# A change to a kernel

A Trainium2 kernel in Tile for eight cores. Each change is traced through the code before it is run; then its result is given, and at the end why.

## The reference

~~~python
import numpy as np
import jax
import jax.numpy as jnp
def _softmax(x, axis=-1):
    return jax.nn.softmax(x, axis=axis)
def _gelu(x):
    return jax.nn.gelu(x, approximate=True)
def _silu(x):
    return jax.nn.silu(x)
def _sigmoid(x):
    return jax.nn.sigmoid(x)
def _layernorm(x, axis=-1, eps=1e-05):
    m = jnp.mean(x, axis=axis, keepdims=True)
    v = jnp.var(x, axis=axis, keepdims=True)
    return (x - m) / jnp.sqrt(v + eps)
def _scatter_add(tgt, idx, src, axis=0):
    return tgt.at[idx].add(src)
def _segment_sum(src, seg, n):
    return jax.ops.segment_sum(src, seg, n)
kernel_name = 'mk_xattn_seq_d1_seqx_r8_3158ad'
def setup_float32(seed: int=0):
    np.random.seed(seed)
    _w = jnp.asarray
    def _rec_inputs():
        import jax
        import jax.numpy as jnp
        _rk = jax.random.key(0)
        x = -0.000719 + 1.001 * jax.random.normal(jax.random.fold_in(_rk, 1), (16, 128, 160), jnp.float32)
        _lenS = 128 - jax.random.randint(jax.random.fold_in(_rk, 7), (16,), 0, max(1, 128 // 4) + 1, jnp.int32)
        _lenS2 = 128 - jax.random.randint(jax.random.fold_in(_rk, 8), (16,), 0, max(1, 128 // 4) + 1, jnp.int32)
        _ctx_2048P = jax.random.normal(jax.random.fold_in(_rk, 11), (16, 16, 256), jnp.float32)
        _ctx_2048c = jax.random.dirichlet(jax.random.fold_in(_rk, 511), 0.3 * jnp.ones((16,), jnp.float32), (16, 128))
        _ctx_2048t = jnp.einsum('bsk,bkd->bsd', _ctx_2048c, _ctx_2048P)
        _ctx_2048t = _ctx_2048t * jax.lax.rsqrt(jnp.mean(jnp.square(_ctx_2048t)) + 1e-12) * 0.953939
        ctx_2048 = 0.00257118 + 0.99863 * (_ctx_2048t + 0.3 * jax.random.normal(jax.random.fold_in(_rk, 611), (16, 128, 256), jnp.float32))
        fside_S_0 = jax.random.uniform(jax.random.fold_in(_rk, 12), (128,), jnp.float32, 0.0, 0.999706)
        return (x, ctx_2048, fside_S_0)
    x, ctx_2048, fside_S_0 = _rec_inputs()
    def _L0_xattn_setup():
        import jax, jax.numpy as jnp
        import numpy as np
        HEADS = 20
        NUM_TOKENS = 4
        IP_SCALE = 1.0
        SEM_SCALE = 0.5
        RESCALE = 1.0
        EPS = 1e-12
        def _l2norm(x, axis=-1):
            n = jnp.sqrt(jnp.sum(x * x, axis=axis, keepdims=True))
            return x / jnp.maximum(n, EPS)
        key = jax.random.key(0)
        ks = jax.random.split(key, 10)
        B, S, C = (2, 128, 160)
        T, E = (81, 256)
        inp = {'hidden_states': jax.random.normal(ks[0], (B, S, C), jnp.float32), 'encoder_hidden_states': jax.random.normal(ks[1], (B, T, E), jnp.float32), 'spatial_mask': jax.random.uniform(ks[2], (S,), jnp.float32), 'W_q': jax.random.normal(ks[3], (C, C), jnp.float32) * C ** (-0.5), 'W_k': jax.random.normal(ks[4], (E, C), jnp.float32) * E ** (-0.5), 'W_v': jax.random.normal(ks[5], (E, C), jnp.float32) * E ** (-0.5), 'W_k_ip': jax.random.normal(ks[6], (E, C), jnp.float32) * E ** (-0.5), 'W_v_ip': jax.random.normal(ks[7], (E, C), jnp.float32) * E ** (-0.5), 'W_out': jax.random.normal(ks[8], (C, C), jnp.float32) * C ** (-0.5), 'b_out': jnp.zeros((C,), jnp.float32)}
        return inp
    _L0_xattn_all = _L0_xattn_setup()
    _L0_xattn_in = {k: v for k, v in _L0_xattn_all.items() if k in ('W_q', 'W_k', 'W_v', 'W_k_ip', 'W_v_ip', 'W_out', 'b_out')}
    del _L0_xattn_all
    return {'x': x, 'ctx_2048': ctx_2048, 'fside_S_0': fside_S_0, 'L0_xattn_W_q': _L0_xattn_in['W_q'], 'L0_xattn_W_k': _L0_xattn_in['W_k'], 'L0_xattn_W_v': _L0_xattn_in['W_v'], 'L0_xattn_W_k_ip': _L0_xattn_in['W_k_ip'], 'L0_xattn_W_v_ip': _L0_xattn_in['W_v_ip'], 'L0_xattn_W_out': _L0_xattn_in['W_out'], 'L0_xattn_b_out': _L0_xattn_in['b_out']}
def reference_float32(x, ctx_2048, fside_S_0, L0_xattn_W_q, L0_xattn_W_k, L0_xattn_W_v, L0_xattn_W_k_ip, L0_xattn_W_v_ip, L0_xattn_W_out, L0_xattn_b_out):
    import jax
    import jax.numpy as jnp
    def _L0_xattn_ref(hidden_states, encoder_hidden_states, spatial_mask, W_q, W_k, W_v, W_k_ip, W_v_ip, W_out, b_out):
        import jax, jax.numpy as jnp
        import numpy as np
        HEADS = 20
        NUM_TOKENS = 4
        IP_SCALE = 1.0
        SEM_SCALE = 0.5
        RESCALE = 1.0
        EPS = 1e-12
        def _l2norm(x, axis=-1):
            n = jnp.sqrt(jnp.sum(x * x, axis=axis, keepdims=True))
            return x / jnp.maximum(n, EPS)
        B, S, C = hidden_states.shape
        H = HEADS
        Dh = C // H
        attn_scale = Dh ** (-0.5)
        residual = hidden_states
        text_ehs = encoder_hidden_states[:, :-NUM_TOKENS]
        ip_ehs = encoder_hidden_states[:, -NUM_TOKENS:]
        def heads(x):
            return x.reshape(B, -1, H, Dh).transpose(0, 2, 1, 3)
        q = heads(hidden_states @ W_q)
        k_t = heads(text_ehs @ W_k)
        v_t = heads(text_ehs @ W_v)
        scores_t = jnp.einsum('bhsd,bhtd->bhst', q, k_t) * attn_scale
        probs_t = jax.nn.softmax(scores_t, axis=-1)
        text_out = jnp.einsum('bhst,bhtd->bhsd', probs_t, v_t)
        text_out = text_out.transpose(0, 2, 1, 3).reshape(B, S, C)
        k_ip = heads(ip_ehs @ W_k_ip)
        v_ip = heads(ip_ehs @ W_v_ip)
        attn_scores = jnp.einsum('bhsd,bhnd->bhsn', q, k_ip) * attn_scale
        qsem = jnp.einsum('bhst,bte->bhse', probs_t, text_ehs)
        qsem = _l2norm(qsem)
        ip_n = _l2norm(ip_ehs)
        sem = jnp.einsum('bhse,bne->bhsn', qsem, ip_n)
        sem = jax.lax.stop_gradient(sem)
        fused = attn_scores + SEM_SCALE * sem
        probs_ip = jax.nn.softmax(fused, axis=-1)
        probs_ip = probs_ip * spatial_mask[None, None, :, None]
        ip_out = jnp.einsum('bhsn,bhnd->bhsd', probs_ip, v_ip)
        ip_out = ip_out.transpose(0, 2, 1, 3).reshape(B, S, C)
        out = text_out + IP_SCALE * ip_out
        out = out @ W_out + b_out
        out = out + residual
        return out / RESCALE
    x = _L0_xattn_ref(x, ctx_2048, fside_S_0, L0_xattn_W_q, L0_xattn_W_k, L0_xattn_W_v, L0_xattn_W_k_ip, L0_xattn_W_v_ip, L0_xattn_W_out, L0_xattn_b_out)
    return x
_drawn_inputs = setup_float32
def setup_float32(seed=0):
    import zlib
    import numpy as np
    out = dict(_drawn_inputs(seed))
    spreads = {'L0_xattn_b_out': (0.0, 0.1)}
    factors = {}
    for name, (base, spread) in spreads.items():
        noise = np.random.default_rng([zlib.crc32(name.encode()), seed]).standard_normal(out[name].shape)
        drawn = base * np.exp(spread * noise) if base else spread * noise
        out[name] = jnp.asarray(drawn.astype(out[name].dtype))
    for name, factor in factors.items():
        out[name] = (out[name] * factor).astype(out[name].dtype)
    return out
def setup_inputs():
    return {k: jnp.asarray(v).astype(jnp.bfloat16) for k, v in setup_float32(0).items()}
def reference(**inputs):
    out = reference_float32(**{k: v.astype(jnp.float32) for k, v in inputs.items()})
    return jax.tree.map(lambda v: v.astype(jnp.bfloat16), out)
~~~

## The kernel

This version passes the check below.

~~~python
import numpy as np
import ml_dtypes
from concourse import mybir
from concourse.libnrt import PhysicalAddress, get_dma_mask_from_physical, logical_to_physical_core_id
DT = mybir.dt.bfloat16
F32 = mybir.dt.float32
ACT = mybir.ActivationFunctionType
ALU = mybir.AluOpType
AX = mybir.AxisListType
B, S, C, H, D, E, T, N = 2, 128, 160, 20, 8, 256, 124, 4
SC = float(D) ** -0.5
EPS = 1e-12
EPS2 = 1e-24
LSC = 2.0 ** 40
RSC = 2.0 ** 20
def input_shard_spec():
    core = ("core_a", "core_b", "hbm")
    return {"x": (core, None, None), "ctx_2048": (core, None, None)}
def _consts():
    p = np.arange(128)
    mask4 = ((p[:, None] // D) % 4 == np.arange(4)[None, :]).astype(float)
    head = (p[:, None] // 4 == np.arange(H)[None, :]).astype(float)
    sel = (p[:, None] - T == np.arange(N)[None, :]).astype(float)
    one = (p[:, None] < T).astype(float)
    return np.concatenate([mask4, head, one, sel], 1).astype(ml_dtypes.bfloat16)
def kernel(tc, ins, outs):
    nc = tc.nc
    out = outs[0]
    cnp = _consts()
    consts = nc.inline_tensor(cnp, name="consts")
    PE, DVE, AE, POOL = (mybir.EngineType.PE, mybir.EngineType.DVE, mybir.EngineType.Activation, mybir.EngineType.Pool)
    with (
        tc.sbuf_pool(name="sb", bufs=1) as sb,
        tc.sbuf_pool(name="wk", bufs=2) as wk,
        tc.psum_pool(name="ps", bufs=1) as ps,
        tc.manual_schedule(engines={PE, DVE, AE, POOL}),
    ):
        cst = sb.tile([128, cnp.shape[1]], DT, name="cst")
        x2 = sb.tile([128, 2, C], DT, name="x2")
        ctx_sb = sb.tile([128, B, E], DT, name="ctx_sb")
        wq = sb.tile([80, 2, C], DT, name="wq")
        wo = sb.tile([80, 2, C], DT, name="wo")
        wk_ = sb.tile([128, 2, C], DT, name="wk_")
        wv = sb.tile([128, 2, C], DT, name="wv")
        wki = sb.tile([128, 2, C], DT, name="wki")
        wvi = sb.tile([128, 2, C], DT, name="wvi")
        bias = sb.tile([1, C], DT, name="bias")
        smask = sb.tile([128, 1], DT, name="smask")
        idb = sb.tile([128, 128], DT, name="idb")
        ones = sb.tile([128, 512], DT, name="ones")
        warm = sb.tile([128, 256], DT, name="warm")
        R = sb.tile([128, B, H, 17], DT, name="R")
        every = sb.tile([128, 8, 2 * C], DT, name="every")
        w2 = lambda a: a.rearrange("(p j) c -> p j c", j=2)
        nc.sync.dma_start(out=x2[:], in_=ins["x"].rearrange("b (s j) c -> (b s) j c", j=2))
        nc.sync.dma_start(out=ctx_sb[:], in_=ins["ctx_2048"].rearrange("b s c -> s b c"))
        nc.sync.dma_start(out=wq[:], in_=w2(ins["L0_xattn_W_q"]))
        nc.sync.dma_start(out=wk_[:], in_=w2(ins["L0_xattn_W_k"]))
        nc.sync.dma_start(out=wki[:], in_=w2(ins["L0_xattn_W_k_ip"]))
        nc.sync.dma_start(out=wv[:], in_=w2(ins["L0_xattn_W_v"]))
        nc.sync.dma_start(out=wvi[:], in_=w2(ins["L0_xattn_W_v_ip"]))
        nc.sync.dma_start(out=wo[:], in_=w2(ins["L0_xattn_W_out"]))
        nc.scalar.preload_act_table_set("natural_log_exp_and_others")
        nc.gpsimd.memset(idb[:], 0.0)
        nc.gpsimd.affine_select(idb[:], idb[:], [[-1, 128]], ALU.not_equal, 1.0, base=0, channel_multiplier=1)
        nc.gpsimd.dma_start(out=cst[:], in_=consts[:, :])
        for j in range(2):
            nc.gpsimd.dma_start(out=smask[64 * j:64 * j + 64, :], in_=ins["fside_S_0"].rearrange("(s j o) -> j s o", j=2, o=1)[j])
        nc.gpsimd.dma_start(out=bias[:], in_=ins["L0_xattn_b_out"].rearrange("(o c) -> o c", o=1))
        ident = idb[:]
        mask4 = cst[:, 0:4]
        head = cst[0:80, 4:24]
        onesel = cst[:, 24:29]
        nc.vector.memset(warm[:], 0.0)
        nc.vector.memset(ones[:], 1.0)
        nc.vector.memset(R[:], 0.0)
        RF = R[:].rearrange("p b h c -> p (b h) c")
        def ptile(tag, shape=(128, 512), dt=F32, bufs=1, name=None):
            return ps.tile(list(shape), dt, name=name or tag, tag=tag, bufs=bufs)
        yt = lambda name, **k: ptile("y", bufs=2, name=name, **k)
        st = lambda name: ptile("s2", (128, 2, 512), bufs=2, name=name)
        wps = st("wps")
        def dummy(n, w=128):
            for _ in range(n):
                nc.tensor.matmul(wps[:, 0, 0:w], warm[:, 0:128], warm[:, 0:w], start=True, stop=True)
        dummy(8, 256)
        pX = ptile("pv0", (80, 2, 2, 128), DT, name="pX")
        for jc in range(2):
            for j in range(2):
                nc.tensor.transpose(pX[:, jc, j, :], x2[:, j, jc::2], ident)
        xT = sb.tile([80, 2, 2, 128], DT, name="xT")
        nc.vector.tensor_copy(xT[:], pX[:])
        pT0 = ptile("pv1", (128, 2, 128), DT, name="pT0")
        pT1 = yt("pT1", shape=(128, 2, 128), dt=DT)
        for j in range(2):
            nc.tensor.transpose(pT0[:, j, :], ctx_sb[:, 0, j::2], ident)
        for j in range(2):
            nc.tensor.transpose(pT1[:, j, :], ctx_sb[:, 1, j::2], ident)
        ctxT = sb.tile([128, B, 2, 128], DT, name="ctxT")
        nc.vector.tensor_copy(ctxT[:, 0], pT0[:])
        nc.scalar.copy(ctxT[:, 1], pT1[:])
        sq = sb.tile([128, 2, B, N], DT, name="sq")
        ipT = ctxT[:, :, :, T:128].rearrange("p b j n -> p j b n")
        nc.scalar.activation(sq[:], ipT, ACT.Square)
        dummy(2)
        xs = lambda jc, b: xT[:, jc, :, 64 * b:64 * b + 64]
        pq0 = yt("pq0")
        for j in range(2):
            nc.tensor.matmul(pq0[:, 0:128], wq[:, j, 0:128], xs(j, 0), start=j == 0, stop=j == 1)
        qA = [sb.tile([128, 4, 128], DT, name=f"qA{b}") for b in range(B)]
        qB = sb.tile([64, 4, 128], DT, name="qB")
        qs = sb.tile([128, 2, 128], DT, name="qs")
        m4 = lambda n: mask4[0:n].unsqueeze(2).to_broadcast([n, 4, 128])
        nc.vector.tensor_tensor(qA[0][:], pq0[:, 0:128].unsqueeze(1).to_broadcast([128, 4, 128]), m4(128), ALU.mult)
        kA = sb.tile([128, B, 128], DT, name="kA")
        kB = sb.tile([64, 128], DT, name="kB")
        pk0 = ptile("pv0", name="pk0")
        for w, lo, hi in ((wk_, 0, T), (wki, T, 128)):
            for j in range(2):
                nc.tensor.matmul(pk0[:, lo:hi], w[:, j, 0:128], ctxT[:, 0, j, lo:hi], start=j == 0, stop=j == 1)
        nc.scalar.copy(kA[:, 0], pk0[:, 0:128])
        dummy(1)
        pq1 = ptile("pv1", name="pq1")
        for b in range(B):
            for j in range(2):
                nc.tensor.matmul(pq1[32 * b:32 * b + 32, 128:256], wq[:, j, 128:160], xs(j, b), start=j == 0, stop=j == 1)
        for j in range(2):
            nc.tensor.matmul(pq1[:, 0:128], wq[:, j, 0:128], xs(j, 1), start=j == 0, stop=j == 1)
        pi = pq1
        piv = pi[:, 256:264].rearrange("p (b n) -> p b n", b=B)
        for j in range(2):
            nc.tensor.matmul(piv, ones[:, 0:128], sq[:, j], start=j == 0, stop=j == 1)
        nc.scalar.copy(qs[0:64, 1], pq1[0:64, 128:256])
        nc.scalar.copy(qs[:, 0], pq1[:, 0:128])
        nc.gpsimd.tensor_tensor(qB[:], qs[0:64, 1].unsqueeze(1).to_broadcast([64, 4, 128]), m4(64), ALU.mult)
        nc.gpsimd.tensor_tensor(qA[1][:], qs[:, 0].unsqueeze(1).to_broadcast([128, 4, 128]), m4(128), ALU.mult)
        nc.gpsimd.tensor_copy(RF[:, :, 12:17], onesel.unsqueeze(1).to_broadcast([128, B * H, 5]))
        nc.gpsimd.memset(every[:], 0.0)
        rip = sb.tile([128, B, N], F32, name="rip")
        nc.vector.tensor_scalar(rip[:], piv, EPS2, None, ALU.max)
        G = [sb.tile([128, 128], DT, name=f"G{b}") for b in range(B)]
        gv = [None, None]
        def g_mm(b):
            gv[b] = yt("gv")
            for j in range(2):
                nc.tensor.matmul(gv[b][:, C:C + 128], ctxT[:, b, j, :], ctxT[:, b, j, :], start=j == 0, stop=j == 1)
        def v_mm(b):
            for j in range(2):
                nc.tensor.matmul(gv[b][:, 0:C], ctxT[:, b, j, :], wv[:, j, :], start=j == 0, stop=j == 1)
        def v_evac(b):
            nc.vector.tensor_copy(R[0:T, b, :, 0:8], gv[b][0:T, 0:C].rearrange("p (h d) -> p h d", h=H))
            nc.vector.scalar_tensor_tensor(R[0:T, b, :, 8:12], gv[b][0:T, C + T:C + 128].unsqueeze(1).to_broadcast([T, H, N]), RSC,
                                           rip[0:T, b].unsqueeze(1).to_broadcast([T, H, N]), ALU.mult, ALU.mult)
        eT = [sb.tile([128, H, 128], DT, name=f"eT{b}") for b in range(B)]
        pr = [sb.tile([128, H, 128], DT, name=f"pr{b}") for b in range(B)]
        res = sb.tile([128, 2, C], DT, name="res")
        resf = res[:].rearrange("p j c -> p (j c)")
        seq = [(0, 0), (0, 1), (0, 2), (0, 3), (0, 4), (1, 4), (1, 0), (1, 1), (1, 2), (1, 3)]
        s2 = {}
        def emit_s(u):
            t = st("s2")
            s2[u] = t
            for i, (b, g) in enumerate(seq[2 * u:2 * u + 2]):
                r = slice(32 * g, 32 * g + 32) if g < 4 else slice(32 * b, 32 * b + 32)
                kg = kA[r, b, :] if g < 4 else kB[r, :]
                qg = qA[b][r] if g < 4 else qB[r]
                nc.tensor.matmul(t[:, i], kg, qg.rearrange("p i s -> p (i s)"), start=True, stop=True)
        def emit_exp(u, split=False):
            (b0, g0), (b1, g1) = seq[2 * u:2 * u + 2]
            t = s2[u]
            if b0 == b1 and not split:
                nc.scalar.activation(eT[b0][:, 4 * g0:4 * g0 + 8].rearrange("p h s -> p (h s)"), t[:].rearrange("p u s -> p (u s)"), ACT.Exp, scale=SC)
            else:
                for i, (b, g) in enumerate(seq[2 * u:2 * u + 2]):
                    nc.scalar.activation(eT[b][:, 4 * g:4 * g + 4].rearrange("p h s -> p (h s)"), t[:, i], ACT.Exp, scale=SC)
        emit_s(0)
        emit_s(1)
        nc.scalar.activation(rip[:], rip[:], ACT.Ln, scale=LSC)
        nc.scalar.activation(rip[:], rip[:], ACT.Exp, scale=-0.5)
        g_mm(0)
        emit_exp(0, True)
        pk1 = ptile("pv0", name="pk1")
        for w, lo, hi in ((wk_, 0, T), (wki, T, 128)):
            for b in range(B):
                for j in range(2):
                    nc.tensor.matmul(pk1[32 * b:32 * b + 32, 128 + lo:128 + hi], w[:, j, 128:160], ctxT[:, b, j, lo:hi], start=j == 0, stop=j == 1)
        for w, lo, hi in ((wk_, 0, T), (wki, T, 128)):
            for j in range(2):
                nc.tensor.matmul(pk1[:, lo:hi], w[:, j, 0:128], ctxT[:, 1, j, lo:hi], start=j == 0, stop=j == 1)
        nc.vector.tensor_copy(kB[:], pk1[0:64, 128:256])
        nc.vector.tensor_copy(kA[:, 1], pk1[:, 0:128])
        v_mm(0)
        nc.vector.tensor_copy(G[0][:], gv[0][:, C:C + 128])
        v_evac(0)
        g_mm(1)
        v_mm(1)
        emit_exp(1)
        nc.vector.tensor_copy(G[1][:], gv[1][:, C:C + 128])
        v_evac(1)
        pvt = [ptile(f"pv{b}", name=f"pvt{b}") for b in range(B)]
        ov = [pvt[b][:, 0:H * 17].rearrange("p (h c) -> p h c", h=H) for b in range(B)]
        nn = [pvt[b][:, 340:340 + H] for b in range(B)]
        ys = {}
        def emit_y(i):
            b, g = seq[i]
            y = yt("y", shape=(128, 4, 128))
            ys[i] = y
            nc.tensor.matmul(y[0:T], G[b][0:T, 0:T], eT[b][0:T, 4 * g:4 * g + 4], start=True, stop=True)
        def emit_pv(i):
            b, g = seq[i]
            for h in range(4 * g, 4 * g + 4):
                nc.tensor.matmul(ov[b][:, h], eT[b][:, h], R[:, b, h], start=True, stop=True)
        def emit_mul(i, pool=False):
            b, g = seq[i]
            hs = slice(4 * g, 4 * g + 4)
            if pool:
                ye = wk.tile([128, 4, 128], DT, name="ye")
                nc.scalar.copy(ye[0:T], ys[i][0:T])
                nc.gpsimd.tensor_tensor(pr[b][0:T, hs], ye[0:T], eT[b][0:T, hs], ALU.mult)
            else:
                nc.vector.tensor_tensor(pr[b][0:T, hs], ys[i][0:T], eT[b][0:T, hs], ALU.mult)
        def emit_nn(i):
            b, g = seq[i]
            for h in range(4 * g, 4 * g + 4):
                nc.tensor.matmul(nn[b][:, h:h + 1], pr[b][0:T, h], ones[0:T, 0:1], start=True, stop=True)
        U = sb.tile([80, B, C], DT, name="U")
        vip = sb.tile([80, 2, B, N], DT, name="vip")
        vbd = sb.tile([80, 2, B, H, N], DT, name="vbd")
        def emit_u1():
            pvi = yt("pvi")
            pviv = pvi[0:80, 0:16].rearrange("p (i b n) -> p i b n", i=2, b=B)
            for i in range(2):
                for j in range(2):
                    nc.tensor.matmul(pviv[:, i], wvi[:, j, i::2], ctxT[:, :, j, T:128], start=j == 0, stop=j == 1)
            nc.vector.tensor_copy(vip[:], pviv)
            for i in range(2):
                nc.gpsimd.tensor_tensor(vbd[:, i], vip[:, i].unsqueeze(2).to_broadcast([80, B, H, N]),
                                        head.unsqueeze(1).unsqueeze(3).to_broadcast([80, B, H, N]), ALU.mult)
        def emit_u2():
            pu = yt("pu")
            for b in range(B):
                for i in range(2):
                    nc.tensor.matmul(pu[0:80, b * C:b * C + C], vbd[:, i, b].rearrange("p h n -> p (h n)"), wo[:, i, :], start=i == 0, stop=i == 1)
            nc.scalar.copy(U[:].rearrange("p b c -> p (b c)"), pu[0:80, 0:B * C])
        tl = [dict(), dict()]
        def wt(b, name, shape, dt=F32):
            t = wk.tile(shape, dt, name=name)
            tl[b][name] = t
            return t
        def tail_a(b):
            rz = wt(b, "rz", [128, H])
            nc.vector.reciprocal(rz[:], ov[b][:, :, 12])
            on = wt(b, "on", [128, H * D], DT)
            nc.vector.tensor_tensor(on[:].rearrange("p (h c) -> p h c", h=H), ov[b][:, :, 0:8], rz[:].unsqueeze(2).to_broadcast([128, H, 8]), ALU.mult)
        def tail_t(b):
            po = yt("po", shape=(80, 2, 128), dt=DT)
            on = tl[b]["on"]
            for j in range(2):
                nc.tensor.transpose(po[:, j], on[:, j::2], ident)
            oT = wt(b, "oT", [80, 2, 128], DT)
            nc.scalar.copy(oT[:], po[:])
        def tail_x(b):
            lx = wt(b, "lx", [128, H])
            nc.scalar.activation(lx[:], nn[b], ACT.Ln)
            rn = wt(b, "rn", [128, H])
            nc.scalar.activation(rn[:], lx[:], ACT.Exp, scale=-0.5)
        def tail_c(b):
            c = wt(b, "c", [128, H, N])
            nc.vector.tensor_tensor(c[:], ov[b][:, :, 8:12], tl[b]["rn"][:].unsqueeze(2).to_broadcast([128, H, N]), ALU.mult)
            f = wt(b, "f", [128, H, N])
            nc.scalar.activation(f[:], c[:], ACT.Exp, scale=0.5)
        def tail_w0(b):
            w0 = wt(b, "w0", [128, H, N])
            nc.vector.tensor_tensor(w0[:], tl[b]["f"][:], ov[b][:, :, 13:17], ALU.mult)
        def tail_zs(b):
            zs = wt(b, "zs", [128, H])
            nc.vector.reduce_sum(zs[:], tl[b]["w0"][:], axis=AX.X)
        def tail_rzs(b):
            rzs = wt(b, "rzs", [128, H])
            nc.vector.reciprocal(rzs[:], tl[b]["zs"][:])
        def tail_w(b):
            w = wt(b, "w", [128, H, N], DT)
            nc.vector.scalar_tensor_tensor(w[:], tl[b]["w0"][:], smask[:], tl[b]["rzs"][:].unsqueeze(2).to_broadcast([128, H, N]), ALU.mult, ALU.mult)
        def tail_f1(b):
            pb = slice(64 * b, 64 * b + 64)
            pf = st("pf")
            tl[b]["pf"] = pf
            for j in range(2):
                cs = slice(64 * j, 64 * j + 64)
                nc.tensor.matmul(pf[pb, j, 0:C], ident[:, pb], x2[:, j, :], start=True, stop=False)
                nc.tensor.matmul(pf[pb, j, 0:C], ones[0:1, 0:64], bias[:], start=False, stop=False)
                for i in range(2):
                    nc.tensor.matmul(pf[pb, j, 0:C], tl[b]["oT"][:, i, cs], wo[:, i], start=False, stop=False)
        def tail_f2(b):
            pw = yt("pw", shape=(80, 128), dt=DT)
            nc.tensor.transpose(pw[:], tl[b]["w"][:].rearrange("p h n -> p (h n)"), ident)
            wT = wt(b, "wT", [80, 128], DT)
            nc.vector.tensor_copy(wT[:], pw[:])
            pb = slice(64 * b, 64 * b + 64)
            pf = tl[b]["pf"]
            for j in range(2):
                nc.tensor.matmul(pf[pb, j, 0:C], wT[:, 64 * j:64 * j + 64], U[:, b], start=False, stop=True)
            if b == 0:
                nc.vector.tensor_copy(res[pb], pf[pb, :, 0:C])
            else:
                nc.scalar.copy(res[pb], pf[pb, :, 0:C])
        outv = out.rearrange("(r b) (s j) c -> b s r (j c)", r=8, j=2)
        def send(cc, b):
            pb = slice(64 * b, 64 * b + 64)
            recv = cc.sems[b]
            nc.sync.dma_start(out=outv[b][:, 0], in_=resf[pb])
            for arm in tc.SwitchCoreId([mybir.EngineType.Pool], n=128):
                r = arm.logical % 8
                root = logical_to_physical_core_id(arm.logical - r, 0, trn_type="TRN2")
                if r == 0:
                    if b == 0:
                        cc.wait_entry_barrier(synchronizes=[every[:]])
                    n = sum(bin(get_dma_mask_from_physical(logical_to_physical_core_id(arm.logical + k, 0, trn_type="TRN2"), root)).count("1") for k in range(1, 8))
                    cc.wait_inc(recv, n, acquire=[every[pb]])
                else:
                    pa = PhysicalAddress.from_phys(root)
                    cc.remote_dma(every[pb, r], resf[pb], remote_sem=recv, pid=pa.pnc, routing_id=pa.rid,
                                  dma_engine_mask=get_dma_mask_from_physical(arm.pa.phys, root))
            nc.sync.dma_start(out=outv[b][:, 1:8], in_=every[pb, 1:8])
        with tc.collective(replica_groups=[list(range(8))], shared_outs=[every[:]], sems=2) as cc:
            emit_y(0)
            emit_s(2)
            emit_y(1)
            emit_mul(0)
            emit_mul(1)
            emit_pv(0)
            emit_pv(1)
            emit_exp(2)
            emit_nn(0)
            emit_y(2)
            emit_s(3)
            emit_mul(2, True)
            emit_exp(3)
            emit_nn(1)
            emit_y(3)
            emit_mul(3)
            emit_pv(2)
            emit_pv(3)
            emit_y(4)
            emit_mul(4)
            emit_pv(4)
            emit_s(4)
            emit_nn(3)
            emit_u1()
            emit_y(5)
            emit_pv(5)
            emit_mul(5, True)
            emit_exp(4, True)
            emit_nn(2)
            emit_nn(4)
            emit_y(6)
            emit_mul(6)
            emit_pv(6)
            tail_a(0)
            emit_u2()
            emit_y(7)
            emit_mul(7)
            emit_pv(7)
            emit_nn(5)
            emit_nn(6)
            tail_x(0)
            emit_y(8)
            emit_mul(8)
            emit_pv(8)
            emit_nn(7)
            tail_t(0)
            emit_y(9)
            emit_mul(9)
            emit_pv(9)
            emit_nn(8)
            tail_c(0)
            emit_nn(9)
            tail_f1(0)
            tail_x(1)
            tail_a(1)
            tail_w0(0)
            tail_zs(0)
            tail_t(1)
            tail_c(1)
            tail_f1(1)
            tail_rzs(0)
            tail_w(0)
            tail_w0(1)
            tail_zs(1)
            tail_f2(0)
            tail_rzs(1)
            tail_w(1)
            tail_f2(1)
            send(cc, 0)
            send(cc, 1)
~~~

## The check

Each version is built for the chip and then run in the instruction-level simulator with its race detector on. The run must end, and the outputs must be finite and agree with the reference within bounds. A version can fail by a data race, a semaphore race, a deadlock, NaN or inf, wrong values, a read of memory that it has not written, or a refusal by the build. The simulator fills memory that was never written with NaN and refuses most reads of bytes that still belong to an earlier tile. Tile gives a tile its slot at its first write; tiles of one tag take their slots in the order in which the code first writes them, while other ready work may be reordered; a deadlock over slots is found when the kernel is built.

## Change 1, to the kernel above

~~~diff
--- before.py
+++ after.py
@@ -39,12 +39,12 @@
         x2 = sb.tile([128, 2, C], DT, name="x2")
         ctx_sb = sb.tile([128, B, E], DT, name="ctx_sb")
         wq = sb.tile([80, 2, C], DT, name="wq")
-        wo = sb.tile([80, 2, C], DT, name="wo")
+        wo = sb.tile([81, 2, C], DT, name="wo")
         wk_ = sb.tile([128, 2, C], DT, name="wk_")
         wv = sb.tile([128, 2, C], DT, name="wv")
         wki = sb.tile([128, 2, C], DT, name="wki")
         wvi = sb.tile([128, 2, C], DT, name="wvi")
-        bias = sb.tile([1, C], DT, name="bias")
+        oT = [sb.tile([81, 2, 128], DT, name=f"oT{b}") for b in range(B)]
         smask = sb.tile([128, 1], DT, name="smask")
         idb = sb.tile([128, 128], DT, name="idb")
         ones = sb.tile([128, 512], DT, name="ones")
@@ -52,6 +52,7 @@
         R = sb.tile([128, B, H, 17], DT, name="R")
         every = sb.tile([128, 8, 2 * C], DT, name="every")
         w2 = lambda a: a.rearrange("(p j) c -> p j c", j=2)
+        nc.vector.memset(wo[64:81, 1, :], 0.0)
         nc.sync.dma_start(out=x2[:], in_=ins["x"].rearrange("b (s j) c -> (b s) j c", j=2))
         nc.sync.dma_start(out=ctx_sb[:], in_=ins["ctx_2048"].rearrange("b s c -> s b c"))
         nc.sync.dma_start(out=wq[:], in_=w2(ins["L0_xattn_W_q"]))
@@ -59,31 +60,36 @@
         nc.sync.dma_start(out=wki[:], in_=w2(ins["L0_xattn_W_k_ip"]))
         nc.sync.dma_start(out=wv[:], in_=w2(ins["L0_xattn_W_v"]))
         nc.sync.dma_start(out=wvi[:], in_=w2(ins["L0_xattn_W_v_ip"]))
-        nc.sync.dma_start(out=wo[:], in_=w2(ins["L0_xattn_W_out"]))
+        nc.sync.dma_start(out=wo[0:80], in_=w2(ins["L0_xattn_W_out"]))
         nc.scalar.preload_act_table_set("natural_log_exp_and_others")
         nc.gpsimd.memset(idb[:], 0.0)
+        nc.vector.memset(warm[:], 0.0)
         nc.gpsimd.affine_select(idb[:], idb[:], [[-1, 128]], ALU.not_equal, 1.0, base=0, channel_multiplier=1)
         nc.gpsimd.dma_start(out=cst[:], in_=consts[:, :])
         for j in range(2):
             nc.gpsimd.dma_start(out=smask[64 * j:64 * j + 64, :], in_=ins["fside_S_0"].rearrange("(s j o) -> j s o", j=2, o=1)[j])
-        nc.gpsimd.dma_start(out=bias[:], in_=ins["L0_xattn_b_out"].rearrange("(o c) -> o c", o=1))
+        nc.gpsimd.dma_start(out=wo[80:81, 0, :], in_=ins["L0_xattn_b_out"].rearrange("(o c) -> o c", o=1))
         ident = idb[:]
         mask4 = cst[:, 0:4]
         head = cst[0:80, 4:24]
         onesel = cst[:, 24:29]
-        nc.vector.memset(warm[:], 0.0)
         nc.vector.memset(ones[:], 1.0)
         nc.vector.memset(R[:], 0.0)
+        for b in range(B):
+            nc.vector.memset(oT[b][64:81], 1.0)
         RF = R[:].rearrange("p b h c -> p (b h) c")
         def ptile(tag, shape=(128, 512), dt=F32, bufs=1, name=None):
             return ps.tile(list(shape), dt, name=name or tag, tag=tag, bufs=bufs)
-        yt = lambda name, **k: ptile("y", bufs=2, name=name, **k)
-        st = lambda name: ptile("s2", (128, 2, 512), bufs=2, name=name)
+        yt = lambda name, **k: ptile("y", bufs=3, name=name, **k)
+        st = lambda name, **k: ptile("s", bufs=3, name=name, **k)
         wps = st("wps")
-        def dummy(n, w=128):
+        def dummy(n, w=128, ap=None):
+            ap = wps[:] if ap is None else ap
             for _ in range(n):
-                nc.tensor.matmul(wps[:, 0, 0:w], warm[:, 0:128], warm[:, 0:w], start=True, stop=True)
-        dummy(8, 256)
+                nc.tensor.matmul(ap[:, 0:w], warm[:, 0:128], warm[:, 0:w], start=True, stop=True)
+        dummy(7, 256)
+        nc.gpsimd.tensor_copy(RF[:, :, 12:17], onesel.unsqueeze(1).to_broadcast([128, B * H, 5]))
+        nc.gpsimd.memset(every[:], 0.0)
         pX = ptile("pv0", (80, 2, 2, 128), DT, name="pX")
         for jc in range(2):
             for j in range(2):
@@ -102,84 +108,65 @@
         sq = sb.tile([128, 2, B, N], DT, name="sq")
         ipT = ctxT[:, :, :, T:128].rearrange("p b j n -> p j b n")
         nc.scalar.activation(sq[:], ipT, ACT.Square)
-        dummy(2)
+        dummy(1)
         xs = lambda jc, b: xT[:, jc, :, 64 * b:64 * b + 64]
-        pq0 = yt("pq0")
-        for j in range(2):
-            nc.tensor.matmul(pq0[:, 0:128], wq[:, j, 0:128], xs(j, 0), start=j == 0, stop=j == 1)
         qA = [sb.tile([128, 4, 128], DT, name=f"qA{b}") for b in range(B)]
         qB = sb.tile([64, 4, 128], DT, name="qB")
         qs = sb.tile([128, 2, 128], DT, name="qs")
-        m4 = lambda n: mask4[0:n].unsqueeze(2).to_broadcast([n, 4, 128])
-        nc.vector.tensor_tensor(qA[0][:], pq0[:, 0:128].unsqueeze(1).to_broadcast([128, 4, 128]), m4(128), ALU.mult)
         kA = sb.tile([128, B, 128], DT, name="kA")
         kB = sb.tile([64, 128], DT, name="kB")
+        G = sb.tile([128, B, 128], DT, name="G")
+        rip = sb.tile([128, B, N], F32, name="rip")
+        m4 = lambda n: mask4[0:n].unsqueeze(2).to_broadcast([n, 4, 128])
+        pq0 = yt("pq0")
+        for j in range(2):
+            nc.tensor.matmul(pq0[:, 0:128], wq[:, j, 0:128], xs(j, 0), start=j == 0, stop=j == 1)
+        nc.vector.tensor_tensor(qA[0][:], pq0[:, 0:128].unsqueeze(1).to_broadcast([128, 4, 128]), m4(128), ALU.mult)
         pk0 = ptile("pv0", name="pk0")
         for w, lo, hi in ((wk_, 0, T), (wki, T, 128)):
             for j in range(2):
                 nc.tensor.matmul(pk0[:, lo:hi], w[:, j, 0:128], ctxT[:, 0, j, lo:hi], start=j == 0, stop=j == 1)
         nc.scalar.copy(kA[:, 0], pk0[:, 0:128])
-        dummy(1)
+        gg = yt("gg", shape=(128, B, 128))
+        for b in range(B):
+            for j in range(2):
+                nc.tensor.matmul(gg[:, b], ctxT[:, b, j, :], ctxT[:, b, j, :], start=j == 0, stop=j == 1)
+        nc.scalar.copy(G[:], gg[:])
         pq1 = ptile("pv1", name="pq1")
-        for b in range(B):
-            for j in range(2):
-                nc.tensor.matmul(pq1[32 * b:32 * b + 32, 128:256], wq[:, j, 128:160], xs(j, b), start=j == 0, stop=j == 1)
         for j in range(2):
             nc.tensor.matmul(pq1[:, 0:128], wq[:, j, 0:128], xs(j, 1), start=j == 0, stop=j == 1)
-        pi = pq1
-        piv = pi[:, 256:264].rearrange("p (b n) -> p b n", b=B)
-        for j in range(2):
-            nc.tensor.matmul(piv, ones[:, 0:128], sq[:, j], start=j == 0, stop=j == 1)
-        nc.scalar.copy(qs[0:64, 1], pq1[0:64, 128:256])
-        nc.scalar.copy(qs[:, 0], pq1[:, 0:128])
-        nc.gpsimd.tensor_tensor(qB[:], qs[0:64, 1].unsqueeze(1).to_broadcast([64, 4, 128]), m4(64), ALU.mult)
-        nc.gpsimd.tensor_tensor(qA[1][:], qs[:, 0].unsqueeze(1).to_broadcast([128, 4, 128]), m4(128), ALU.mult)
-        nc.gpsimd.tensor_copy(RF[:, :, 12:17], onesel.unsqueeze(1).to_broadcast([128, B * H, 5]))
-        nc.gpsimd.memset(every[:], 0.0)
-        rip = sb.tile([128, B, N], F32, name="rip")
-        nc.vector.tensor_scalar(rip[:], piv, EPS2, None, ALU.max)
-        G = [sb.tile([128, 128], DT, name=f"G{b}") for b in range(B)]
-        gv = [None, None]
-        def g_mm(b):
-            gv[b] = yt("gv")
-            for j in range(2):
-                nc.tensor.matmul(gv[b][:, C:C + 128], ctxT[:, b, j, :], ctxT[:, b, j, :], start=j == 0, stop=j == 1)
-        def v_mm(b):
-            for j in range(2):
-                nc.tensor.matmul(gv[b][:, 0:C], ctxT[:, b, j, :], wv[:, j, :], start=j == 0, stop=j == 1)
-        def v_evac(b):
-            nc.vector.tensor_copy(R[0:T, b, :, 0:8], gv[b][0:T, 0:C].rearrange("p (h d) -> p h d", h=H))
-            nc.vector.scalar_tensor_tensor(R[0:T, b, :, 8:12], gv[b][0:T, C + T:C + 128].unsqueeze(1).to_broadcast([T, H, N]), RSC,
-                                           rip[0:T, b].unsqueeze(1).to_broadcast([T, H, N]), ALU.mult, ALU.mult)
+        nc.vector.tensor_copy(qs[:, 0], pq1[:, 0:128])
         eT = [sb.tile([128, H, 128], DT, name=f"eT{b}") for b in range(B)]
         pr = [sb.tile([128, H, 128], DT, name=f"pr{b}") for b in range(B)]
         res = sb.tile([128, 2, C], DT, name="res")
         resf = res[:].rearrange("p j c -> p (j c)")
         seq = [(0, 0), (0, 1), (0, 2), (0, 3), (0, 4), (1, 4), (1, 0), (1, 1), (1, 2), (1, 3)]
         s2 = {}
-        def emit_s(u):
-            t = st("s2")
-            s2[u] = t
-            for i, (b, g) in enumerate(seq[2 * u:2 * u + 2]):
-                r = slice(32 * g, 32 * g + 32) if g < 4 else slice(32 * b, 32 * b + 32)
-                kg = kA[r, b, :] if g < 4 else kB[r, :]
-                qg = qA[b][r] if g < 4 else qB[r]
-                nc.tensor.matmul(t[:, i], kg, qg.rearrange("p i s -> p (i s)"), start=True, stop=True)
-        def emit_exp(u, split=False):
-            (b0, g0), (b1, g1) = seq[2 * u:2 * u + 2]
-            t = s2[u]
-            if b0 == b1 and not split:
-                nc.scalar.activation(eT[b0][:, 4 * g0:4 * g0 + 8].rearrange("p h s -> p (h s)"), t[:].rearrange("p u s -> p (u s)"), ACT.Exp, scale=SC)
-            else:
-                for i, (b, g) in enumerate(seq[2 * u:2 * u + 2]):
-                    nc.scalar.activation(eT[b][:, 4 * g:4 * g + 4].rearrange("p h s -> p (h s)"), t[:, i], ACT.Exp, scale=SC)
-        emit_s(0)
-        emit_s(1)
-        nc.scalar.activation(rip[:], rip[:], ACT.Ln, scale=LSC)
-        nc.scalar.activation(rip[:], rip[:], ACT.Exp, scale=-0.5)
-        g_mm(0)
-        emit_exp(0, True)
-        pk1 = ptile("pv0", name="pk1")
+        def emit_s(i):
+            b, g = seq[i]
+            s2[i] = st("s")
+            r = slice(32 * g, 32 * g + 32) if g < 4 else slice(32 * b, 32 * b + 32)
+            kg = kA[r, b, :] if g < 4 else kB[r, :]
+            qg = qA[b][r] if g < 4 else qB[r]
+            nc.tensor.matmul(s2[i][:], kg, qg.rearrange("p i s -> p (i s)"), start=True, stop=True)
+        def emit_exp(i):
+            b, g = seq[i]
+            nc.scalar.activation(eT[b][:, 4 * g:4 * g + 4].rearrange("p h s -> p (h s)"), s2[i][:], ACT.Exp, scale=SC)
+        for i in range(3):
+            emit_s(i)
+        pqb = yt("pqb")
+        for b in range(B):
+            for j in range(2):
+                nc.tensor.matmul(pqb[32 * b:32 * b + 32, 0:128], wq[:, j, 128:160], xs(j, b), start=j == 0, stop=j == 1)
+        piv = pqb[:, 128:136].rearrange("p (b n) -> p b n", b=B)
+        for j in range(2):
+            nc.tensor.matmul(piv, ones[:, 0:128], sq[:, j], start=j == 0, stop=j == 1)
+        nc.vector.tensor_copy(qs[0:64, 1], pqb[0:64, 0:128])
+        nc.vector.tensor_scalar(rip[:], piv, EPS2, None, ALU.max)
+        nc.gpsimd.tensor_tensor(qB[:], qs[0:64, 1].unsqueeze(1).to_broadcast([64, 4, 128]), m4(64), ALU.mult)
+        nc.gpsimd.tensor_tensor(qA[1][:], qs[:, 0].unsqueeze(1).to_broadcast([128, 4, 128]), m4(128), ALU.mult)
+        emit_exp(0)
+        pk1 = yt("pk1")
         for w, lo, hi in ((wk_, 0, T), (wki, T, 128)):
             for b in range(B):
                 for j in range(2):
@@ -189,13 +176,20 @@
                 nc.tensor.matmul(pk1[:, lo:hi], w[:, j, 0:128], ctxT[:, 1, j, lo:hi], start=j == 0, stop=j == 1)
         nc.vector.tensor_copy(kB[:], pk1[0:64, 128:256])
         nc.vector.tensor_copy(kA[:, 1], pk1[:, 0:128])
-        v_mm(0)
-        nc.vector.tensor_copy(G[0][:], gv[0][:, C:C + 128])
+        pvv = yt("pvv", shape=(128, B, C))
+        for b in range(B):
+            for j in range(2):
+                nc.tensor.matmul(pvv[:, b], ctxT[:, b, j, :], wv[:, j, :], start=j == 0, stop=j == 1)
+        nc.scalar.activation(rip[:], rip[:], ACT.Ln, scale=LSC)
+        emit_exp(1)
+        nc.scalar.activation(rip[:], rip[:], ACT.Exp, scale=-0.5)
+        emit_exp(2)
+        def v_evac(b):
+            nc.vector.tensor_copy(R[0:T, b, :, 0:8], pvv[0:T, b].rearrange("p (h d) -> p h d", h=H))
+        def ti(b):
+            nc.vector.scalar_tensor_tensor(R[0:T, b, :, 8:12], G[0:T, b, T:128].unsqueeze(1).to_broadcast([T, H, N]), RSC,
+                                           rip[0:T, b].unsqueeze(1).to_broadcast([T, H, N]), ALU.mult, ALU.mult)
         v_evac(0)
-        g_mm(1)
-        v_mm(1)
-        emit_exp(1)
-        nc.vector.tensor_copy(G[1][:], gv[1][:, C:C + 128])
         v_evac(1)
         pvt = [ptile(f"pv{b}", name=f"pvt{b}") for b in range(B)]
         ov = [pvt[b][:, 0:H * 17].rearrange("p (h c) -> p h c", h=H) for b in range(B)]
@@ -205,20 +199,21 @@
             b, g = seq[i]
             y = yt("y", shape=(128, 4, 128))
             ys[i] = y
-            nc.tensor.matmul(y[0:T], G[b][0:T, 0:T], eT[b][0:T, 4 * g:4 * g + 4], start=True, stop=True)
+            nc.tensor.matmul(y[0:T], G[0:T, b, 0:T], eT[b][0:T, 4 * g:4 * g + 4], start=True, stop=True)
         def emit_pv(i):
             b, g = seq[i]
             for h in range(4 * g, 4 * g + 4):
                 nc.tensor.matmul(ov[b][:, h], eT[b][:, h], R[:, b, h], start=True, stop=True)
-        def emit_mul(i, pool=False):
+        def emit_mul(i):
             b, g = seq[i]
             hs = slice(4 * g, 4 * g + 4)
-            if pool:
-                ye = wk.tile([128, 4, 128], DT, name="ye")
-                nc.scalar.copy(ye[0:T], ys[i][0:T])
-                nc.gpsimd.tensor_tensor(pr[b][0:T, hs], ye[0:T], eT[b][0:T, hs], ALU.mult)
-            else:
-                nc.vector.tensor_tensor(pr[b][0:T, hs], ys[i][0:T], eT[b][0:T, hs], ALU.mult)
+            nc.vector.tensor_tensor(pr[b][0:T, hs], ys[i][0:T], eT[b][0:T, hs], ALU.mult)
+        def emit_pmul(i):
+            b, g = seq[i]
+            hs = slice(4 * g, 4 * g + 4)
+            ye = wk.tile([128, 4, 128], DT, name="ye")
+            nc.scalar.copy(ye[0:T], ys[i][0:T])
+            nc.gpsimd.tensor_tensor(pr[b][0:T, hs], ye[0:T], eT[b][0:T, hs], ALU.mult)
         def emit_nn(i):
             b, g = seq[i]
             for h in range(4 * g, 4 * g + 4):
@@ -240,7 +235,7 @@
             pu = yt("pu")
             for b in range(B):
                 for i in range(2):
-                    nc.tensor.matmul(pu[0:80, b * C:b * C + C], vbd[:, i, b].rearrange("p h n -> p (h n)"), wo[:, i, :], start=i == 0, stop=i == 1)
+                    nc.tensor.matmul(pu[0:80, b * C:b * C + C], vbd[:, i, b].rearrange("p h n -> p (h n)"), wo[0:80, i, :], start=i == 0, stop=i == 1)
             nc.scalar.copy(U[:].rearrange("p b c -> p (b c)"), pu[0:80, 0:B * C])
         tl = [dict(), dict()]
         def wt(b, name, shape, dt=F32):
@@ -252,13 +247,12 @@
             nc.vector.reciprocal(rz[:], ov[b][:, :, 12])
             on = wt(b, "on", [128, H * D], DT)
             nc.vector.tensor_tensor(on[:].rearrange("p (h c) -> p h c", h=H), ov[b][:, :, 0:8], rz[:].unsqueeze(2).to_broadcast([128, H, 8]), ALU.mult)
-        def tail_t(b):
-            po = yt("po", shape=(80, 2, 128), dt=DT)
+        def tail_t(b, eng):
+            po = st("po", shape=(80, 2, 128), dt=DT)
             on = tl[b]["on"]
             for j in range(2):
                 nc.tensor.transpose(po[:, j], on[:, j::2], ident)
-            oT = wt(b, "oT", [80, 2, 128], DT)
-            nc.scalar.copy(oT[:], po[:])
+            eng(oT[b][0:80], po[:])
         def tail_x(b):
             lx = wt(b, "lx", [128, H])
             nc.scalar.activation(lx[:], nn[b], ACT.Ln)
@@ -281,29 +275,30 @@
         def tail_w(b):
             w = wt(b, "w", [128, H, N], DT)
             nc.vector.scalar_tensor_tensor(w[:], tl[b]["w0"][:], smask[:], tl[b]["rzs"][:].unsqueeze(2).to_broadcast([128, H, N]), ALU.mult, ALU.mult)
-        def tail_f1(b):
+        def tail_f1(b, sep):
             pb = slice(64 * b, 64 * b + 64)
-            pf = st("pf")
+            if sep:
+                pf = [st(f"pf{b}{j}")[pb, 0:C] for j in range(2)]
+            else:
+                t = st(f"pf{b}")
+                pf = [t[pb, j * C:j * C + C] for j in range(2)]
+                tl[b]["pfa"] = t[pb, 0:2 * C]
             tl[b]["pf"] = pf
+            if not sep:
+                nc.tensor.matmul(tl[b]["pfa"], ident[:, pb], x2[:].rearrange("p j c -> p (j c)"), start=True, stop=False)
             for j in range(2):
                 cs = slice(64 * j, 64 * j + 64)
-                nc.tensor.matmul(pf[pb, j, 0:C], ident[:, pb], x2[:, j, :], start=True, stop=False)
-                nc.tensor.matmul(pf[pb, j, 0:C], ones[0:1, 0:64], bias[:], start=False, stop=False)
+                if sep:
+                    nc.tensor.matmul(pf[j], ident[:, pb], x2[:, j, :], start=True, stop=False)
                 for i in range(2):
-                    nc.tensor.matmul(pf[pb, j, 0:C], tl[b]["oT"][:, i, cs], wo[:, i], start=False, stop=False)
-        def tail_f2(b):
+                    nc.tensor.matmul(pf[j], oT[b][:, i, cs], wo[:, i], start=False, stop=False)
+        def tail_f2(b, eng):
             pw = yt("pw", shape=(80, 128), dt=DT)
             nc.tensor.transpose(pw[:], tl[b]["w"][:].rearrange("p h n -> p (h n)"), ident)
             wT = wt(b, "wT", [80, 128], DT)
-            nc.vector.tensor_copy(wT[:], pw[:])
-            pb = slice(64 * b, 64 * b + 64)
-            pf = tl[b]["pf"]
-            for j in range(2):
-                nc.tensor.matmul(pf[pb, j, 0:C], wT[:, 64 * j:64 * j + 64], U[:, b], start=False, stop=True)
-            if b == 0:
-                nc.vector.tensor_copy(res[pb], pf[pb, :, 0:C])
-            else:
-                nc.scalar.copy(res[pb], pf[pb, :, 0:C])
+            eng(wT[:], pw[:])
+            for j in range(2):
+                nc.tensor.matmul(tl[b]["pf"][j], wT[:, 64 * j:64 * j + 64], U[:, b], start=False, stop=b == 1 or j == 1)
         outv = out.rearrange("(r b) (s j) c -> b s r (j c)", r=8, j=2)
         def send(cc, b):
             pb = slice(64 * b, 64 * b + 64)
@@ -322,74 +317,89 @@
                     cc.remote_dma(every[pb, r], resf[pb], remote_sem=recv, pid=pa.pnc, routing_id=pa.rid,
                                   dma_engine_mask=get_dma_mask_from_physical(arm.pa.phys, root))
             nc.sync.dma_start(out=outv[b][:, 1:8], in_=every[pb, 1:8])
+        acopy = nc.scalar.copy
+        vcopy = nc.vector.tensor_copy
         with tc.collective(replica_groups=[list(range(8))], shared_outs=[every[:]], sems=2) as cc:
+            emit_s(3)
             emit_y(0)
-            emit_s(2)
+            emit_u1()
+            emit_mul(0)
+            ti(0)
+            emit_exp(3)
+            emit_s(4)
             emit_y(1)
-            emit_mul(0)
             emit_mul(1)
+            ti(1)
             emit_pv(0)
             emit_pv(1)
-            emit_exp(2)
+            emit_exp(4)
+            emit_s(5)
+            emit_y(2)
+            emit_pv(2)
             emit_nn(0)
-            emit_y(2)
-            emit_s(3)
-            emit_mul(2, True)
-            emit_exp(3)
-            emit_nn(1)
+            emit_pmul(2)
+            emit_exp(5)
+            emit_s(6)
             emit_y(3)
             emit_mul(3)
-            emit_pv(2)
             emit_pv(3)
+            emit_nn(1)
+            emit_exp(6)
+            emit_s(7)
             emit_y(4)
             emit_mul(4)
             emit_pv(4)
-            emit_s(4)
-            emit_nn(3)
-            emit_u1()
+            emit_exp(7)
+            emit_s(8)
             emit_y(5)
             emit_pv(5)
-            emit_mul(5, True)
-            emit_exp(4, True)
+            emit_pmul(5)
             emit_nn(2)
-            emit_nn(4)
+            emit_nn(3)
+            emit_exp(8)
+            emit_s(9)
             emit_y(6)
             emit_mul(6)
+            emit_nn(4)
             emit_pv(6)
             tail_a(0)
-            emit_u2()
+            emit_exp(9)
             emit_y(7)
             emit_mul(7)
             emit_pv(7)
-            emit_nn(5)
-            emit_nn(6)
             tail_x(0)
             emit_y(8)
             emit_mul(8)
+            emit_nn(5)
+            emit_nn(6)
             emit_pv(8)
-            emit_nn(7)
-            tail_t(0)
+            tail_t(0, acopy)
             emit_y(9)
+            tail_c(0)
             emit_mul(9)
             emit_pv(9)
+            emit_nn(7)
+            emit_u2()
+            tail_f1(0, False)
             emit_nn(8)
-            tail_c(0)
             emit_nn(9)
-            tail_f1(0)
             tail_x(1)
             tail_a(1)
             tail_w0(0)
+            tail_t(1, acopy)
             tail_zs(0)
-            tail_t(1)
             tail_c(1)
-            tail_f1(1)
+            tail_f1(1, True)
             tail_rzs(0)
-            tail_w(0)
             tail_w0(1)
             tail_zs(1)
-            tail_f2(0)
+            tail_w(0)
             tail_rzs(1)
             tail_w(1)
-            tail_f2(1)
+            tail_f2(0, acopy)
+            tail_f2(1, vcopy)
+            acopy(res[0:64].rearrange("p j c -> p (j c)"), tl[0]["pfa"])
+            vcopy(res[64:128, 0], tl[1]["pf"][0])
+            acopy(res[64:128, 1], tl[1]["pf"][1])
             send(cc, 0)
             send(cc, 1)
~~~

### Trace

1. The diff in order.
- `wo` grows to 81 partitions, `bias` goes, and `oT` becomes two fixed tiles `[81, 2, 128]`.
- A vector memset covers `wo[64:81, 1, :]`. The weight DMA goes to `wo[0:80]` and the bias DMA to `wo[80:81, 0, :]`. The `warm` memset moves up, and memsets of `oT[b][64:81]` to 1.0 are added.
- PSUM tags: `y` goes from 2 to 3 buffers; `s2` (2 buffers of 2 banks) becomes `s` (3 of 1 bank).
- `dummy` gets shorter runs. The Pool copy into `RF[:, :, 12:17]` and the memset of `every` move up.
- `gg`, `pqb`, `pk1` and `pvv` are now `y` tiles. `G` is one tile. `ti(b)` writes `R[.., 8:12]` from SBUF `G`.
- `emit_s` and `emit_exp` work on one unit each. `emit_mul` splits off `emit_pmul`.
- `tail_t` takes its PSUM from `s`. `tail_f1` has two layouts. `tail_f2` loses its evacuation, which moves to the end. The order list changes.

2. PSUM space. Before: 2 + 4 + 1 + 1 = 8 banks. After: `y` 3, `s` 3, `pv0`, `pv1`, again 8. Largest tiles: `s2[i]` and `y` are 512 fp32 = 2048 B, `pvv` is 2*160*4 = 1280 B, `gg` 1024 B and `pqb` 136 columns. Each fits one bank.

3. Who writes row 80 of `wo`? `wo[80, 0]` comes from the bias DMA and `wo[80, 1]` from the memset of zeros. Rows 64 to 79 of slot 1 are zeroed and then overwritten by the weight DMA, which is traced later, so the overlap is ordered by tile history. `emit_u2` reads `wo[0:80, i, :]`, matching K=80 of `vbd`.

4. Row 80 of `oT`: `memset(oT[b][64:81], 1.0)` starts at partition 64 with 17 rows. `eng(oT[b][0:80], po[:])` later replaces rows 0 to 79. The K=81 products therefore add 1*bias for i=0 and 1*0 for i=1, so the bias enters once per j. That replaces the removed `ones[0:1, 0:64]` by `bias[:]` matmul.

5. Tag `y`, three slots, in write order: pT1, pq0, gg, pqb, pk1, pvv, y0, pvi, y1, y2 to y9, pu, pw(0), pw(1). Does each new tile find the one three back already given its readers?
- pqb needs pT1 (`scalar.copy` of ctxT); pk1 needs pq0; pvv needs gg (`copy(G[:], gg[:])`).
- y0 needs pqb (`qs[0:64, 1]`, `rip`); pvi needs pk1; y1 needs pvv (both `v_evac`).
- y2 needs y0: `emit_mul(0)` stands before. y3 needs pvi, y4 needs y1, y5 needs y2: `emit_pmul(2)` stands before. y8 needs y5: `emit_pmul(5)` is earlier.
- pu needs y7; pw(0) and pw(1) need y8 and y9, both multiplied by then.
No cycle here.

6. Tag `s`: wps, s0, s1, s2, s3 to s9, po(0), pf0, po(1), pf10, pf11. s2 needs the `wps` slot, last written by `dummy(1)`. s3 comes after `emit_exp(0)`, s4 after exp(1), s5 after exp(2), s6 after exp(3), and s9 after exp(6). po(0) needs s7 and exp(7) is emitted; pf0 needs s8; po(1) needs s9 and exp(9) is emitted.

7. Is the tail of `s` a deadlock? pf0 stays live to the final `acopy(..., tl[0]["pfa"])`, which needs `tail_f2(0)`, behind `tail_f1(1, True)` on TensorE. A strict rotation would give pf11 the slot of pf0 and close a cycle. Slots, however, come from a free pool. po(0) is read by `eng(oT[0][0:80], ...)` and po(1) by the same line for b=1, both before `tail_f1(1, True)`. Two slots can be free, so pf10 and pf11 take them beside pf0: three live tiles, three slots. It closes on the free pool, though with no margin.

8. Accumulation in pf0. `matmul(tl[0]["pfa"], ident[:, 0:64], x2 as (j c), start=True)` writes 320 columns and sets their bits. The oT products into columns 0:160 and 160:320 use start=False, as do the U products. By the PSUM page of the Trainium skill, `first_mm` clears bits over the whole bank on the written quadrants; only one such matmul runs here, so nothing is lost. A start per j would have broken this. pf10 and pf11 have their own banks, each with its own start. The stop is set on the last matmul of bank pf0 only, and `last_mm` has no effect on the chip.

9. Other shared banks. In `pqb`, b=0 fills partitions 0:32 and b=1 32:64; `piv` then starts over all quadrants in columns 128:136. That clears bits, not the finished data in columns 0:128. `gg` and `pvv` run b=0 to completion before b=1 starts. `ov` and `nn` hold single-matmul groups.

10. Are producers ahead of readers in each queue? y(i) and pv(i) follow exp(i) for i = 0, 1, 4, 9. `ti(0)` and `ti(1)` precede `emit_pv(0)`, and the Ln and Exp on `rip` precede both. nn(0), nn(1), nn(2), nn(3), nn(4) all precede `tail_x(0)`; nn(5) to nn(9) precede `tail_x(1)`; each follows its multiply. pv(0) to pv(4) precede `tail_a(0)`; pv(9) precedes `tail_a(1)`. emit_s(4) reads `kB` and `qB`, both written earlier. `U` is written by `emit_u2` before `tail_f2(0)`.

11. R's contents: the memset of R precedes the Pool copy into columns 12:17. Columns 0:8 and 8:12 get rows 0 to 123, and rows 124 to 127 stay zero. The moved copy reads `cst`, whose DMA is traced earlier.

12. `ti` reads `G[0:T, b, T:128]` and `rip[0:T, b]`, both SBUF starting at partition 0: same quadrant, a legal pair. G there is rounded to bf16, about 0.4 percent at most, before a bf16 result. Scale: 2^20 * 2^-20 / norm is unchanged.

13. Final copies: `res[0:64]` as 320 columns from pfa, `res[64:128, 0]` and `[.., 1]` from pf10 and pf11 on different engines and different banks. All of `res` is written before `send`. Pool never touches PSUM: `emit_pmul` copies to `ye` by ScalarE first.

14. Weighing: no certain fault appears. The riskiest access is the first write of pf11 while pf0 is live; it is closed by the early read of po(1) in `eng(oT[b][0:80], po[:])` with free-pool slots. Second is the single stop over two column ranges of pf0. The forecast is that the check passes.

Verdict before the run: it passes the check (chance of passing: 86 in 100).

### Result

The version passed the check.

## Why change 1 passed

A near version gave wrong values:

~~~text
AssertionError: relative error 1.911433e-01 > 2e-2
assert 0.19114328513836382 < 0.02
~~~

From that version to this one:

~~~diff
--- before.py
+++ after.py
@@ -53,4 +53,5 @@
         every = sb.tile([128, 8, 2 * C], DT, name="every")
         w2 = lambda a: a.rearrange("(p j) c -> p j c", j=2)
+        nc.vector.memset(wo[64:81, 1, :], 0.0)
         nc.sync.dma_start(out=x2[:], in_=ins["x"].rearrange("b (s j) c -> (b s) j c", j=2))
         nc.sync.dma_start(out=ctx_sb[:], in_=ins["ctx_2048"].rearrange("b s c -> s b c"))
@@ -64,5 +65,4 @@
         nc.gpsimd.memset(idb[:], 0.0)
         nc.vector.memset(warm[:], 0.0)
-        nc.vector.memset(wo[64:81, 1, :], 0.0)
         nc.gpsimd.affine_select(idb[:], idb[:], [[-1, 128]], ALU.not_equal, 1.0, base=0, channel_multiplier=1)
         nc.gpsimd.dma_start(out=cst[:], in_=consts[:, :])
~~~

The place that could most easily have broken is the overlap of the memset and the weight DMA in `wo`. Only row 80 of slot 1 needs zeros, but `nc.vector.memset(wo[64:81, 1, :], 0.0)` starts at 64 and so also covers rows 64 to 79. Those hold real weights, from `nc.sync.dma_start(out=wo[0:80], in_=w2(ins["L0_xattn_W_out"]))`. Here the memset comes first in the code, so the DMA is the later writer and its data stays.

The near version differs only in that the memset came after that DMA. Tile orders overlapping writes as the code gives them, so the zeros landed last. With `(p j)` and j=2, rows 64 to 79 of slot 1 are the odd rows 129 to 159 of W_out, 16 of 160. Both `tail_f1` and `emit_u2` read them, so half the channels of heads 16 to 19 dropped out of the text and image terms. Zeroed weights leave the result finite, and the run reported `relative error 1.911433e-01 > 2e-2`. No race was reported, since the writes were ordered, just in the wrong sequence.

The bias fold holds as well. `nc.vector.memset(oT[b][64:81], 1.0)` precedes the copy into `oT[b][0:80]`, row 80 of slot 0 comes from the bias DMA, and row 80 of slot 1 is zero. The last-writer rule rests on the code order and this message.

The trace in hindsight. The forecast was right. Step 3 decided it: it names rows 64 to 79 of slot 1 as "zeroed and then overwritten by the weight DMA", which is exactly the order the near version reversed. Step 4 closes the matching overlap in `oT`. Step 14 named the write of pf11 beside the live pf0 as the riskiest access, and the near version's wrong values show that the `wo` order was a real risk too. The pass settles the open doubt of step 7: the build found no slot deadlock for pf11, which step 7 rested on slots being taken from a free pool. In step 8, the single stop over the two column ranges of pf0 also passed in the simulator; no chip run is shown.

To carry over. When a constant row is folded into a weight tile and its memset is widened to start at an earlier partition, check that every load into the overlapped rows stands after the memset in the code; a swapped order is still ordered, so it shows as wrong values and not as a race.
